# A change to a kernel

A Trainium2 kernel in raw Bass. Each change is traced through the code before it is run; then its result is given, and at the end why.

## The inputs

From the reference program:

~~~python
kernel_name = 'mk_hybrid_d1_jaxref_r8_9868c2'
~~~

The reference program's inputs, by name, type and shape:

~~~text
L0_attn_a_x: float32 [2, 1024, 128]
L0_attn_a_W_query: float32 [128, 128]
L0_attn_a_W_key: float32 [128, 128]
L0_attn_a_W_value: float32 [128, 128]
L0_attn_a_W_proj: float32 [128, 128]
L0_attn_a_b_proj: float32 [128]
L0_attn_b_in_proj_w: float32 [384, 128]
L0_attn_b_in_proj_b: float32 [384]
L0_attn_b_out_w: float32 [128, 128]
L0_attn_b_out_b: float32 [128]
L0_ffn_Wr: float32 [8, 128]
L0_ffn_br: float32 [8]
L0_ffn_Wl1: float32 [8, 128, 512]
L0_ffn_bl1: float32 [8, 512]
L0_ffn_Wl2: float32 [8, 256, 128]
L0_ffn_bl2: float32 [8, 128]
L0_ffn_biases_N: float32 [8]
~~~

## The kernel

This version passes the check below. Parts that the changes do not touch are left out, as marked.

~~~python
from contextlib import ExitStack
import concourse.bass as bass
from concourse import mybir
F32 = mybir.dt.float32
BF16 = mybir.dt.bfloat16
F32R = mybir.dt.float32r
ALU = mybir.AluOpType
ACT = mybir.ActivationFunctionType
AX = mybir.AxisListType
P = 128
BATCH, TOKENS, DIM = 2, 1024, 128
ROLL = 32
TILES = TOKENS // P
QUADS = BATCH * 2
QT = 4
QCOLS = QT * P
EPS = 1e-5
A_HEADS, A_DIM = 16, 8
GROUP = 4
GROUPS = A_HEADS // GROUP
UNITS = BATCH * GROUPS
PARTS = 3
# ... lines 23 to 25 left out
VCOLS = A_DIM + 1
A_SCALE = float(A_DIM) ** -0.5
EXPERTS, HID = 8, 256
B_HEADS, B_DIM, WIN = 8, 16, 64
# ... lines 30 to 34 left out
STEPS = []
# ... lines 36 to 39 left out
N_STEPS = len(STEPS)
# ... lines 41 to 49 left out
RING = 3
# ... lines 51 to 86 left out
ITEMS = [(n, f) for n in range(EXPERTS) for f in range(2)]
# ... lines 88 to 120 left out
class Chain:
    def __init__(self, eng, sem):
        self.eng, self.sem, self.n = eng, sem, 0
    def add(self, ins):
        self.n += 1
        return ins.then_inc(self.sem, 1)
    def settle(self):
        if self.n:
# ... lines 129 to 141 stand in the diff
        xn_t = sb("x_normed_t", [P, BATCH, TOKENS + ROLL])
        ident_s = sb("ident_s", [P, P])
        ident_b = sb("ident_b", [P, P], BF16)
# ... lines 145 to 156 left out
        max_parts = sb("max_parts", [P, PARTS, GROUP, QT], BF16)
        max_t = sb("max_t", [PARTS * GROUP * QT, P], BF16)
        ctx_s = sb("ctx_s", [P, QCOLS])
# ... lines 160 to 166 stand in the diff
        bl2_s = sb("bl2_s", [P, DIM])[:]
        mask_s = sb("mask_s", [P, B_HEADS])[:]
        mask_bias = sb("mask_bias", [P, B_HEADS])[:]
        b_win = sb("b_win", [P, 3 * DIM])
# ... lines 171 to 176 stand in the diff
        q_rows = [region_b[0:SCORE_ROWS, (2 * b) * side:(2 * b + 1) * side]
                  .rearrange("r (c h t) -> r c h t", c=2, h=A_HEADS) for b in range(BATCH)]
        k_rows = [region_b[0:SCORE_ROWS, (2 * b + 1) * side:(2 * b + 2) * side].rearrange("r (h t) -> r h t", h=A_HEADS)
                  for b in range(BATCH)]
        part_s = scratch[:, 0:6, :].rearrange("p a q -> p (a q)").bitcast(BF16)\
            .rearrange("p (s c n q) -> p s c n q", s=2, c=2, n=PARTS)
        rest_s = scratch[:, 6:8, :]
        before = nc.sbuf_bytes_remaining
        w1_hi = sb("w1_hi", [P, EXPERTS, 2 * HID], F32R)
        w1_lo = sb("w1_lo", [P, EXPERTS, 2 * HID], F32R)
        w2_hi = sb("w2_hi", [P, EXPERTS, 2, DIM], F32R)
        w2_lo = sb("w2_lo", [P, EXPERTS, 2, DIM], F32R)
        bl1_s = sb("bl1_s", [P, EXPERTS, 4])[:]
        wr_s = sb("wr_s", [P, EXPERTS])[:]
        br_s = sb("br_s", [P, EXPERTS])[:]
# ... lines 192 to 216 stand in the diff
        b_sum = sb("b_sum", [P, 4, B_HEADS])[:]
        b_rec = sb("b_rec", [P, 4, B_HEADS])[:]
# ... lines 219 to 224 stand in the diff
        s_const = sem("constants_loaded")
        s_wa = sem("attn_a_weights_loaded")
# ... lines 227 to 244 left out
        s_rows = [[sem(f"score_rows_loaded_{b}_{n}") for n in ("first", "rest")] for b in range(BATCH)]
# ... lines 246 to 256 left out
        s_pv = sem("pv_done")
# ... lines 258 to 265 left out
        s_w = sem("late_weights_loaded")
# ... lines 267 to 270 left out
        s_ew = sem("expert_weights_ready")
        s_ew_t = sem("expert_weights_transposed")
        s_ew_c = sem("expert_weights_copied")
# ... lines 274 to 281 stand in the diff
        s_xh = sem("xn_t_high_part")
        s_xl = sem("xn_t_low_part")
# ... lines 284 to 286 left out
        s_wlo = sem("weights_low_part")
        s_down = sem("item_down_done")
# ... lines 289 to 299 left out
        s_bs = sem("b_scores_done")
# ... lines 301 to 318 left out
        def b_banks(c):
            return (MISC, 6) if c == 0 else (0, 1)
        def norm_bank(g):
            return 0 if g in (QUADS, 3 * QUADS) else MISC
        def norm_steps(dve, chain, g):
# ... lines 324 to 342 left out
            for t in range(QT):
                nc.vector.tensor_scalar(xn[:, t, :], xs[:, c * QT + t, :], mv[:, t, 0:1], rstd[:, t:t + 1],
                                        ALU.subtract, ALU.mult).then_inc(s_normed, 1)
# ... lines 346 to 354 left out
        def norm_pe(pe, g, bank=MISC):
            pe.wait_ge(s_normed, QT * (g + 1))
            for t in range(QT):
                ins = nc.tensor.transpose(ps[:, bank, t * P:(t + 1) * P], xn[:, t, :], ident_s[:])
            ins.then_inc(s_norm_t, 1)
        def norm_copy(act, g, r=None, bank=MISC):
            b, col = quad_cols(g % QUADS)
            act.wait_ge(s_norm_t, g + 1)
            if r is not None:
                if r >= 2:
                    act.wait_ge(s_up, 2 * len(ITEMS) * (r - 1))
                nc.scalar.copy(xh[:, r % 2, :], ps[:, bank, :]).then_inc(s_xh, 1)
            nc.scalar.copy(xn_t[:, b, col:col + QCOLS], ps[:, bank, :]).then_inc(s_xt, 1)
            if g < QUADS and g % 2:
                nc.scalar.copy(xn_t[:, b, 0:ROLL], ps[:, MISC, QCOLS - ROLL:QCOLS]).then_inc(s_xt, 1)
# ... lines 370 to 373 left out
        def load_late(sp):
            sp.wait_ge(s_pv, N_STEPS * GROUPS)
            sp.dma_start(scratch[:], wl1.rearrange("n d h -> d n h")).then_inc(s_w1, 16)
            sp.dma_start(bl1_s, bl1_t).then_inc(s_w, 16)
            sp.dma_start(bl2_s[0:EXPERTS, :], bl2).then_inc(s_w, 16)
            sp.dma_start(wr_s, wr_t).then_inc(s_w, 16)
            sp.dma_start(br_s, br.partition_broadcast(P)).then_inc(s_w, 16)
            sp.dma_start(bias_s, biases.partition_broadcast(P)).then_inc(s_w, 16)
            sp.dma_start(order_s, order).then_inc(s_w, 16)
            sp.dma_start(b_win[:], b_in_wt).then_inc(s_w, 16)
            sp.dma_start(b_wout, b_out_wt).then_inc(s_w, 16)
            sp.dma_start(b_bin, b_in_b_t).then_inc(s_w, 16)
# ... lines 386 to 392 stand in the diff
                sp.dma_start(scratch[:, 0:4, :].rearrange("p a (n f d) -> p (a n) f d", n=2, f=2)[:, :, f, :],
                             wl2[:, f * P:(f + 1) * P, :].rearrange("n h d -> h n d")).then_inc(s_w2, 16)
        W_PIECES = EXPERTS + EXPERTS // 2
        def w_piece(m):
            if m < EXPERTS:
                return scratch[:, m, :], w1_hi[:, m, :], w1_lo[:, m, :]
            e = slice(2 * (m - EXPERTS), 2 * (m - EXPERTS) + 2)
            raw = scratch[:, m - EXPERTS, :].rearrange("p (n f d) -> p n f d", n=2, f=2)
            return raw, w2_hi[:, e], w2_lo[:, e]
        def w_piece_at(u, sh):
            s, h = divmod(sh, GROUP)
            plain = [t for t in range(N_STEPS) if t not in DIAG]
# ... lines 405 to 409 left out
        def _(sp):
# ... lines 411 to 413 left out
            sp.dma_start(ident_s[:], ident).then_inc(s_const, 16)
            sp.dma_start(ident_b[:], ident_bf).then_inc(s_const, 16)
# ... lines 416 to 418 left out
            sp.dma_start(bproj_s[:], b_proj.partition_broadcast(P)).then_inc(s_wa, 16)
            for b in range(BATCH):
                sp.dma_start(k_rows[b][PAIR_ROWS:SCORE_ROWS], key_rows).then_inc(s_fixed, 16)
                sp.dma_start(q_rows[b][PAIR_ROWS:MAX_ROWS_FROM].rearrange("r c h t -> r (c h t)"),
                             key_rows[PARTS:2 * PARTS].rearrange("r h t -> r (h t)")).then_inc(s_fixed, 16)
            def store_parts(b):
                for half in range(2):
                    cols = slice(half * QCOLS, (half + 1) * QCOLS)
                    sp.wait_ge(s_part3, 4 * b + 2 * half + 1)
                    for n in range(2 * PARTS - 1):
                        sp.dma_start(q_dram[b, half, :, n], part_s[:, 0, half, n % PARTS, :]).then_inc(s_parts_out, 16)
# ... lines 430 to 432 left out
            def load_rows(b):
                sp.wait_ge(s_parts_out, PARTS_OUT * (b + 1))
                for n, hs in enumerate((slice(0, GROUP), slice(GROUP, A_HEADS))):
                    for i in range(PARTS):
                        rows = slice(i * PARTS * A_DIM, (i + 1) * PARTS * A_DIM)
                        sp.dma_start(k_rows[b][rows, hs, :], k_dram[b].rearrange("h n d t -> (n d) h t")[:, hs, :])\
                            .then_inc(s_rows[b][n], 16)
                        for half in range(2):
                            sp.dma_start(q_rows[b][rows, half, hs, :],
                                         q_dram[b, half].rearrange("h n d t -> (n d) h t")
                                         [i * A_DIM:(i + PARTS) * A_DIM, hs, :]).then_inc(s_rows[b][n], 16)
# ... lines 444 to 446 left out
            for n in range(2 * UNITS):
# ... lines 448 to 454 left out
                    load_w2(sp)
# ... lines 456 to 467 stand in the diff
            chain.add(nc.gpsimd.memset(minus_half[:], -0.5))
# ... lines 469 to 472 left out
            for n in range(2 * QUADS):
# ... lines 474 to 478 left out
                nc.gpsimd.tensor_tensor(p[:, 2, :], rest_s[:, n % 2, :], p[:, 1, :], ALU.subtract).then_inc(s_part3, 1)
            def max_parts_of(u, half):
# ... lines 481 to 496 left out
                nc.gpsimd.tensor_tensor(max_parts[:, 2], max_rest[:], max_parts[:, 1], ALU.subtract).then_inc(s_maxp, 1)
                pool.wait_ge(s_maxp, n + 1)
            def mask_of(u, s):
                d = len(DIAG) * u + DIAG.index(s)
                pool.wait_ge(s_probs, GROUP * (N_STEPS * u + s + 1))
# ... lines 502 to 505 left out
            for u in range(UNITS):
                max_parts_of(u, 1)
                for kind, n in PLAN:
                    if kind == "S2" and n % GROUP == GROUP - 1 and n // GROUP in DIAG:
                        mask_of(u, n // GROUP)
                    if kind == "S2" and u == UNITS - 1 and EARLY.get(n) == "NORM":
                        norm_pool(pool, QUADS)
                    if kind == "S2" and w_piece_at(u, n) is not None:
# ... lines 514 to 516 left out
                        nc.gpsimd.tensor_tensor(lo, raw, hi.bitcast(F32), ALU.subtract).then_inc(s_wlo, 1)
                    if kind == "MAX_NEXT" and u + 1 < UNITS:
                        max_parts_of(u + 1, 0)
            def b_k_mask(c, heads):
# ... lines 521 to 528 stand in the diff
                    if f_index == QUADS - 1 and i - FIRST_K_AT - 2 in (0, 2):
# ... lines 530 to 539 stand in the diff
            pool.wait_ge(s_pv, N_STEPS * UNITS)
            chain.add(nc.gpsimd.memset(b_vbd, 0.0))
            chain.add(nc.gpsimd.tensor_scalar(mask_bias, mask_s, b_bin[:, 1:2], None, ALU.mult))
            chain.add(nc.gpsimd.tensor_scalar(b_bout, b_bout, 2.0, None, ALU.mult))
            chain.settle()
            nc.gpsimd.memset(b_mx, 0.0).then_inc(s_late, 1)
            def moe(g0, r0):
                for c in range(QUADS):
# ... lines 548 to 551 left out
                    some = SECOND_NORM_AT + 2 if last else len(ITEMS)
# ... lines 553 to 564 left out
        def _(act):
            def parts_act(n):
# ... lines 567 to 570 left out
                nc.scalar.copy(p[:, 0, :], ps[:, n % 2, :]).then_inc(s_part1, 1)
            def parts_act2(n):
                act.wait_ge(s_rest, n + 1)
                nc.scalar.copy(part_s[:, n % 2, n // 2 % 2, 1, :], rest_s[:, n % 2, :]).then_inc(s_part2, 1)
# ... lines 575 to 587 left out
            def max_copy(u, half):
# ... lines 589 to 592 left out
                nc.scalar.copy(max_t[:], max_bank(ps)).then_inc(s_maxc, 1)
            def exps(u, sh):
# ... lines 595 to 597 left out
                if k >= 2 and h == 0:
                    act.wait_ge(s_pv, k - 1)
# ... lines 600 to 603 left out
            def ctx_copy(u, half):
                n = 2 * u + half
                act.wait_ge(s_pv, N_STEPS * u + LAST_STEP[half] + 1)
                if n:
                    act.wait_ge(s_ctx_t, n)
                nc.scalar.copy(ctx_s[:], ps[:, 6, :]).then_inc(s_ctx_copied, 1)
            def ctx_finish(b, halves=(0, 1)):
                for k in halves:
# ... lines 612 to 614 left out
                    bank = k if b == 0 else 6
                    nc.scalar.copy(ctx_t[:, k * QCOLS:(k + 1) * QCOLS], ps[:, bank, :]).then_inc(s_ctxf, 1)
                    if k == 0:
                        nc.scalar.copy(ctx_t[:, TOKENS:TOKENS + ROLL], ps[:, bank, 0:ROLL]).then_inc(s_ctxf, 1)
# ... lines 619 to 628 stand in the diff
                    if kind == "S2":
                        exps(u, n)
                        m = w_piece_at(u, n)
                        if m is not None:
                            if m < EXPERTS:
# ... lines 634 to 636 left out
                            raw, hi, _ = w_piece(m)
                            nc.scalar.copy(hi, raw).then_inc(s_whi, 1)
                        early = EARLY.get(n) if u == UNITS - 1 else None
                        if early == "TURN":
                            norm_copy(act, QUADS, 0, 0)
# ... lines 642 to 648 stand in the diff
                        max_copy(u + 1, 0)
                    if kind == "CTX_COPY":
# ... lines 651 to 653 left out
            def b_q_copy(c):
                act.wait_ge(s_bqk, 2 * c + 1)
                if c >= 2:
                    act.wait_ge(s_bs, QT * (c - 1))
                nc.scalar.activation(bq_s[:, c % 2, :], ps[:, b_banks(c)[0], :], ACT.Identity, bias=b_bin[:, 0:1])\
                    .then_inc(s_bq_c, 1)
            def b_k_copy(c):
                act.wait_ge(s_bqk, 2 * c + 2)
                if c:
                    act.wait_ge(s_bkp, len(K_POOL) * c)
# ... lines 664 to 671 stand in the diff
                if k >= 3:
                    act.wait_ge(s_down, k - 2)
                nc.scalar.copy(hid_hi[:, k % 3, :], hidden[:, k % 2, :]).then_inc(s_hi, 1)
            def expert_items(f, pieces):
                for i, (n, half) in enumerate(ITEMS):
# ... lines 677 to 688 stand in the diff
                    nc.scalar.activation(silu_s[:, k % 2, :], ps[:, 2 * (k % 2), :], ACT.Silu,
                                         bias=bl1_s[:, n, half:half + 1]).then_inc(s_silu, 1)
# ... lines 691 to 694 left out
            def y_copy(f):
                act.wait_ge(s_down, len(ITEMS) * (f + 1))
                if f:
                    act.wait_ge(s_y_t, f)
                nc.scalar.copy(y_s, ps[:, 5, :]).then_inc(s_y_c, 1)
# ... lines 700 to 722 left out
            def b_pt_copy(p):
# ... lines 724 to 726 left out
                nc.scalar.copy(b_pt[:, p % 2], ps[:, 4, :].rearrange("p (g q) -> p g q", g=B_PAIRS)).then_inc(s_bpt_c, 1)
            def b_ot_copy(p):
# ... lines 729 to 731 left out
                nc.scalar.copy(b_ot[:, p % 2, :], ps[:, MISC, 0:P]).then_inc(s_bot_c, 1)
            for kind, n in B_PLAN:
# ... lines 734 to 744 left out
                if kind == "O":
                    b_ot_copy(n)
# ... lines 747 to 753 stand in the diff
            chain = Chain(dve, s_dve)
            nc.vector.memset(ps[:, 6, :], 0.0).then_inc(s_ctx_clear, 1)
            for b in range(BATCH):
                for g in (2 * b, 2 * b + 1):
                    norm_dve(dve, chain, g)
                for n in range(4 * b, 4 * b + 4):
# ... lines 760 to 762 left out
                    nc.vector.tensor_tensor(rest_s[:, n % 2, :], ps[:, n % 2, :], part_s[:, n % 2, n // 2 % 2, 0, :],
                                            ALU.subtract).then_inc(s_rest, 1)
# ... lines 765 to 776 left out
            def ctx_norm(u, half):
# ... lines 778 to 789 left out
                nc.vector.tensor_tensor(dst.rearrange("p t (g d) -> p t g d", g=GROUP), v[:, :, :, 0:A_DIM],
                                        ctx_rec[:].unsqueeze(3).to_broadcast([P, QT, GROUP, A_DIM]),
                                        ALU.mult).then_inc(s_ctx_n, 1)
# ... lines 793 to 802 left out
            def x_low_steps(g, r):
# ... lines 804 to 806 left out
                if r >= 2:
                    dve.wait_ge(s_up, 2 * len(ITEMS) * (r - 1))
                nc.vector.tensor_tensor(xl[:, r % 2, :], xn_t[:, b, col:col + QCOLS], xh[:, r % 2, :].bitcast(F32),
                                        ALU.subtract).then_inc(s_xl, 1)
                yield
            def route_steps(g, r, bank=MISC):
                bc = lambda v: v.unsqueeze(2).to_broadcast([P, QT, EXPERTS])
                row = lambda v: v.unsqueeze(1).to_broadcast([P, QT, EXPERTS])
# ... lines 815 to 821 stand in the diff
                                             row(br_s), ALU.add))
                yield
                chain.settle()
                chain.add(nc.vector.tensor_reduce(smax, score, AX.X, ALU.max))
                yield
                chain.settle()
                nc.vector.tensor_tensor(shifted, score, bc(smax), ALU.subtract).then_inc(s_rshift, 1)
                yield
                chain.settle()
                chain.add(nc.vector.tensor_tensor(biased, score, row(bias_s), ALU.add))
                yield
# ... lines 833 to 875 left out
                yield
                chain.settle()
                chain.add(nc.vector.tensor_tensor(wts, e, bc(srec), ALU.mult))
                yield
                chain.settle()
                chain.add(nc.vector.tensor_tensor(wts, wts, sel1, ALU.mult))
                yield
                chain.settle()
                chain.add(nc.vector.tensor_reduce(vsum, wts, AX.X, ALU.add))
                yield
                chain.settle()
# ... lines 887 to 905 stand in the diff
                    pass
            for r in range(N_ROUNDS):
                row_max(0, r)
            for u in range(UNITS):
                for kind, n in PLAN:
                    if kind == "S1" and u + 1 < UNITS:
# ... lines 912 to 916 left out
                    early = EARLY.get(n) if kind == "S2" and u == UNITS - 1 else None
                    if early == "NORM":
                        norm_dve(dve, chain, QUADS)
                    if early == "ROUTER":
                        dve.wait_ge(s_w, W_ALL)
# ... lines 922 to 928 left out
            def low(k):
                dve.wait_ge(s_hi, k + 1)
                if k >= 3:
                    dve.wait_ge(s_down, k - 2)
                nc.vector.tensor_tensor(hid_lo[:, k % 3, :], hidden[:, k % 2, :], hid_hi[:, k % 3, :].bitcast(F32),
                                        ALU.subtract).then_inc(s_lo, 1)
            def b_v(c):
                for k in range(2):
# ... lines 937 to 939 left out
                    for e in range(2):
                        lanes = slice(WIN * e, WIN * (e + 1))
                        src = ps[lanes, b_banks(c)[k], :].rearrange("p (w g e d) -> p w g e d", w=4, g=B_PAIRS, e=2)[:, :, :, e, :]
# ... lines 943 to 946 left out
            def b_k_mask(c, heads):
# ... lines 948 to 955 stand in the diff
                    for steps, first, count in between:
                        if i >= first:
                            for _ in range(count):
                                if next(steps, "end") == "end":
                                    break
                for i, (n, half) in enumerate(ITEMS):
                    k = len(ITEMS) * f + i
                    dve.wait_ge(s_silu, k + 1)
                    dve.wait_ge(s_up, 2 * k + 2)
                    if k >= 2:
                        dve.wait_ge(s_hid, k - 1)
                    nc.vector.scalar_tensor_tensor(out=gated[:, k % 2, :], in0=ps[:, 2 * (k % 2) + 1, :],
                                                   scalar=bl1_s[:, n, 2 + half:3 + half], in1=silu_s[:, k % 2, :],
                                                   op0=ALU.add, op1=ALU.mult).then_inc(s_gate, 1)
# ... lines 970 to 1006 left out
            def b_shift(p, take):
                dve.wait_ge(s_bs, p + 1)
# ... lines 1009 to 1015 left out
                nc.vector.tensor_tensor(b_p[:, p % 3], s, b_mx[:, p % 2].unsqueeze(2).to_broadcast([P, B_HEADS, WIN]),
                                        ALU.subtract).then_inc(s_bshift, 1)
# ... lines 1018 to 1028 left out
            def b_norm(p):
# ... lines 1030 to 1033 left out
                nc.vector.tensor_tensor(b_o[:, p % 2, :].rearrange("p (h d) -> p h d", h=B_HEADS),
                                        ps[:, 6, 0:DIM].rearrange("p (h d) -> p h d", h=B_HEADS),
                                        b_rec[:, p % 4].unsqueeze(2).to_broadcast([P, B_HEADS, B_DIM]),
                                        ALU.mult).then_inc(s_bo_n, 1)
# ... lines 1038 to 1078 left out
        def _(pe):
# ... lines 1080 to 1082 left out
            for b in range(BATCH):
# ... lines 1084 to 1088 left out
                for k in range(2):
# ... lines 1090 to 1098 left out
                    for t in range(QT):
                        ins = nc.tensor.matmul(ps[:, 2 + c % 2, t * P:(t + 1) * P], cols[:, t * P:(t + 1) * P],
                                               wa[:, 2, :], start=True, stop=True)
                    ins.then_inc(s_v_psum, 1)
            pe.wait_ge(s_v, QUADS)
            pe.wait_ge(s_ones, 1)
            def score_queries(u, r):
# ... lines 1106 to 1114 left out
                ins = nc.tensor.matmul(ps[:, n % RING, 0:w],
# ... lines 1116 to 1118 left out
                if diagonal:
                    ins = nc.tensor.matmul(ps[:, n % RING, w - P:w], ident_b[:], causal_s[:], start=False, stop=True)
                ins.then_inc(s_s1, 1)
# ... lines 1122 to 1146 left out
            def weigh_values(u, s):
                c, j, q, w = STEPS[s]
                b, hg = divmod(u, GROUPS)
                pe.wait_ge(s_probs, GROUP * (N_STEPS * u + s + 1))
# ... lines 1151 to 1154 left out
                for h in range(GROUP):
                    ins = nc.tensor.matmul(ps[32 * h:32 * h + VCOLS, 6, q - c * QCOLS:q - c * QCOLS + w],
                                           v_s[:, b * TILES + j, hg * GROUP + h, :], probs[:, s % 2, h, 0:w],
                                           start=(j == 0), stop=(j == 4 * c + 3))
                ins.then_inc(s_pv, 1)
            def turn_ctx(u, half):
# ... lines 1161 to 1166 left out
                else:
                    pe.wait_ge(s_maxc, min(2 * u + 3, 2 * UNITS))
                for t in range(QT):
                    ins = nc.tensor.transpose(ps[:, MISC, t * P:(t + 1) * P], ctx_s[:, t * P:(t + 1) * P], ident_s[:])
                ins.then_inc(s_ctx_t, 1)
            def turn_context(b, k, bank):
                for t in range(QT):
                    ins = nc.tensor.transpose(ps[:, bank, t * P:(t + 1) * P], ctx_tok[:, k * QT + t, :], ident_s[:])
                ins.then_inc(s_ctxf_t, 1)
            def project_context(b, k, bank):
                for t in range(QT):
                    col = ROLL + (k * QT + t) * P
                    ins = nc.tensor.matmul(ps[:, bank, t * P:(t + 1) * P], ctx_t[:, col:col + P], wa[:, 3, :],
                                           start=True, stop=True)
                ins.then_inc(s_proj, 1)
# ... lines 1182 to 1204 left out
            def router(g, r, bank=MISC):
                b, col = quad_cols(g % QUADS)
                pe.wait_ge(s_xt, xt_count(g))
                for t in range(QT):
# ... lines 1209 to 1225 stand in the diff
                if r == HALF_ROUNDS + RING:
                    turn_max(0, 0)
            for u in range(UNITS):
                for kind, n in PLAN:
                    if kind == "S1" and u + 1 < UNITS:
# ... lines 1231 to 1237 left out
                    if kind == "MAX_NEXT" and u + 1 < UNITS:
# ... lines 1239 to 1243 left out
                    early = EARLY.get(n) if kind == "S2" and u == UNITS - 1 else None
                    if early == "TURN":
                        norm_pe(pe, QUADS, 0)
                    if early == "ROUTER":
# ... lines 1248 to 1254 stand in the diff
                    finish_batch_0()
            def products(dst, w_hi, w_lo, v_hi, v_lo, start, stop):
                nc.tensor.matmul(dst, w_lo, v_hi, start=start, stop=False)
# ... lines 1258 to 1264 stand in the diff
                    n, half = ITEMS[i]
                    pe.wait_ge(s_lo, k + 1)
                    products(ps[:, 5, :], w2_hi[:, n, half, :], w2_lo[:, n, half, :], hid_hi[:, k % 3, :],
# ... lines 1268 to 1278 stand in the diff
                        h = s * HID + half * P
                        products(ps[:, 2 * (k % 2) + s, :], w1_hi[:, n, h:h + P], w1_lo[:, n, h:h + P],
                                 xh[:, f % 2, :], xl[:, f % 2, :], True, True).then_inc(s_up, 1)
                    if i == DOWN_LAG:
# ... lines 1283 to 1286 left out
                        nc.tensor.matmul(ps[:, 5, :], bl2_s[0:EXPERTS, :], ew_t[0:EXPERTS, f % 2, :], start=True, stop=False)
# ... lines 1288 to 1299 left out
            def b_qk(c):
# ... lines 1301 to 1306 left out
                for s in range(2):
                    nc.tensor.matmul(ps[:, b_banks(c)[s], :], b_win[:, s * DIM:(s + 1) * DIM],
                                     xn_t[:, b, col:col + QCOLS], start=True, stop=True).then_inc(s_bqk, 1)
            def b_v(c):
                b, col = quad_cols(c)
                for k in range(2):
# ... lines 1313 to 1317 left out
                    for w in range(4):
                        at_col = col + (4 * k + w) * WIN
                        for e in range(2):
                            ins = nc.tensor.matmul(ps[WIN * e:WIN * (e + 1), b_banks(c)[k], w * P:(w + 1) * P],
                                                   xn_t[:, b, at_col:at_col + WIN], b_win[:, 2 * DIM:3 * DIM],
                                                   start=True, stop=True)
                    ins.then_inc(s_bv, 1)
            def finish_y(f):
                pe.wait_ge(s_y_c, f + 1)
# ... lines 1327 to 1333 stand in the diff
            def moe(g0, r0):
                for c in range(QUADS):
                    pieces = {}
                    if c + 1 < QUADS:
                        pieces = {TURN_AT: lambda c=c: norm_pe_after(pe, g0 + c + 1, r0 + c),
                                  ROUTE_AT - 1: lambda c=c: router(g0 + c + 1, r0 + c + 1),
                                  WEIGHTS_AT: lambda c=c: turn_weights(g0 + c + 1, r0 + c + 1)}
                    elif g0 == QUADS:
                        pieces = {TURN_AT: lambda c=c: norm_pe_after(pe, g0 + c + 1, r0 + c),
# ... lines 1343 to 1349 stand in the diff
            def scores(p):
                c, t = divmod(p, QT)
# ... lines 1352 to 1357 left out
                    pe.wait_ge(s_bshift, p - 1)
                for e in range(2):
# ... lines 1360 to 1366 stand in the diff
                if p:
                    pe.wait_ge(s_bpt_c, p)
                for g2 in range(B_PAIRS):
                    ins = nc.tensor.transpose(ps[:, 4, g2 * P:(g2 + 1) * P],
                                              b_p[:, p % 3, 2 * g2:2 * g2 + 2, :].rearrange("p h k -> p (h k)"), ident_s[:])
                ins.then_inc(s_bpt, 1)
            def weigh(p):
# ... lines 1374 to 1378 left out
                for g2 in range(B_PAIRS):
                    for e in range(2):
                        ins = nc.tensor.matmul(ps[WIN * e:WIN * (e + 1), 6, g2 * 32:(g2 + 1) * 32],
                                               b_pt[:, p % 2, g2, WIN * e:WIN * (e + 1)], b_vbd[:, c % 2, 2 * t + e, g2, :],
                                               start=True, stop=True)
                ins.then_inc(s_bo, 1)
            def turn_out(p, free):
# ... lines 1386 to 1389 left out
                nc.tensor.transpose(ps[:, MISC, 0:P], b_o[:, p % 2, :], ident_s[:]).then_inc(s_bot, 1)
# ... lines 1391 to 1398 left out
            for kind, n in B_PLAN:
# ... lines 1400 to 1420 left out
                    out_proj(n)
# ... lines 1422 to 1433 stand in the diff
        bits = np.ascontiguousarray(a, np.float32).view(np.uint32)
        return ((bits + 0x7FFF + ((bits >> 16) & 1)) >> 16).astype(np.uint16)
    def split(a):
        parts = []
        for _ in range(PARTS):
            parts.append(bf(a))
            a = a - (parts[-1].astype(np.uint32) << 16).view(np.float32)
        return np.stack(parts)
    slopes = (np.float32(2.0) ** (np.float32(-8.0) * np.arange(1, A_HEADS + 1, dtype=np.float32) / A_HEADS)).astype(np.float32)
# ... lines 1443 to 1457 stand in the diff
    import numpy as np
    import concourse.bacc as bacc
    from concourse.bass_utils import run_bass_kernel_spmd
    a = {k: np.asarray(v) for k, v in inputs.items()}
    bl1 = a["L0_ffn_bl1"]
    arrays = {
# ... lines 1464 to 1466 left out
        "b_in_b_t": a["L0_attn_b_in_proj_b"].reshape(3, P).T,
# ... lines 1468 to 1483 left out
~~~

## The check

Each version is built for the chip and then run in the instruction-level simulator with its race detector on. The run must end, and the outputs must be finite and agree with the reference within bounds. A version can fail by a data race, a semaphore race, a deadlock, NaN or inf, wrong values, a read of memory that it has not written, or a refusal by the build. The simulator fills memory that was never written with NaN and refuses most reads of bytes that still belong to an earlier tile.

## Change 1, to the kernel above

~~~diff
--- before.py
+++ after.py
@@ -129,13 +129,14 @@
             self.eng.wait_ge(self.sem, self.n)
 def build(nc, x, w_q, w_k, w_v, w_proj, b_proj, b_in_wt, b_in_b, b_in_b_t, b_out_wt, b_out_b,
           wr_t, br, wl1, bl1_t, wl2, bl2, biases, ident, ident_bf, causal, key_rows,
-          expert_rows, head_mask, order, out):
+          head_mask, order, out):
     with ExitStack() as ctx:
         def sb(name, shape, dt=F32):
             return ctx.enter_context(nc.sbuf_tensor(name, shape, dt))
         def sem(name):
             return ctx.enter_context(nc.semaphore(name))
         q_dram = nc.dram_tensor("q_parts", [BATCH, 2, A_HEADS, 2 * PARTS - 1, A_DIM, QCOLS], BF16).ap()
+        ew_dram = nc.dram_tensor("expert_weights", [2, EXPERTS, QCOLS], F32).ap()
         k_dram = nc.dram_tensor("k_parts", [BATCH, A_HEADS, PARTS, A_DIM, TOKENS], BF16).ap()
         xs = sb("x_rolled", [P, BATCH * TILES, DIM])
         xn = sb("x_normed", [P, QT, DIM])
@@ -160,7 +161,6 @@
         ctx_rec = sb("ctx_rec", [P, QT, GROUP])
         ctx_tok = sb("ctx_tok", [P, TILES, DIM])
         ctx_t = sb("ctx_t", [P, TOKENS + ROLL])
-        exp_rows = sb("exp_rows", [PARTS * EXPERTS, EXPERTS, P], BF16)
         b_wout = sb("b_wout", [P, DIM])[:]
         b_bv = sb("b_bv", [P, DIM])[:]
         b_bout = sb("b_bout", [P, DIM])[:]
@@ -171,6 +171,7 @@
         with ExitStack() as early:
             region = early.enter_context(nc.sbuf_tensor("stacked_q_k", [P, BATCH, A_HEADS * TOKENS], F32))
             probs = early.enter_context(nc.sbuf_tensor("probs", [P, 2, GROUP, QCOLS], F32))
+            scratch_from = nc.sbuf_bytes_remaining
             scratch = early.enter_context(nc.sbuf_tensor("scratch", [P, 8, QCOLS], F32))
         region_b = region[:].rearrange("p b w -> p (b w)").bitcast(BF16)
         side = A_HEADS * TOKENS
@@ -192,25 +193,21 @@
         bias_s = sb("bias_s", [P, EXPERTS])[:]
         order_s = sb("order_s", [P, EXPERTS])[:]
         b_bin = sb("b_bin", [P, 3])[:]
-        r_s = [sb(f"route_{n}", [P, QT, EXPERTS])[:] for n in range(10)]
+        r_s = [sb(f"route_{n}", [P, QT, EXPERTS])[:] for n in range(9)]
         route_sums = sb("route_sums", [P, 9, QT])
         r_m = [route_sums[:, n] for n in range(9)]
-        ew_parts = sb("ew_parts", [P, QT, PARTS, EXPERTS], BF16)[:]
-        ew_rows = sb("ew_rows", [P, 2, QCOLS], BF16)[:]
         ew_t = sb("ew_t", [EXPERTS, 2, QCOLS])
         xh = sb("xn_t_hi", [P, 2, QCOLS], F32R)
         xl = sb("xn_t_lo", [P, 2, QCOLS], F32R)
         assert before - nc.sbuf_bytes_remaining <= 4 * A_HEADS * TOKENS
         silu_s = sb("silu", [P, 2, QCOLS])[:]
         gated = sb("gated", [P, 2, QCOLS])[:]
-        ew_wide = sb("ew_wide", [P, 2, QCOLS])[:]
         hidden = sb("hidden", [P, 2, QCOLS])[:]
         hid_hi = sb("hidden_hi", [P, 3, QCOLS], F32R)
         hid_lo = sb("hidden_lo", [P, 3, QCOLS], F32R)
         y_s = sb("y_s", [P, QCOLS])[:]
         bq_s = sb("bq_s", [P, 2, QCOLS])[:]
         bk1_s = sb("bk1_s", [P, QCOLS])[:]
-        bk_s = sb("bk_s", [P, 2, B_HEADS, QCOLS])[:]
         b_vbd = sb("b_vbd", [P, 2, WINS_PER_QUAD, B_PAIRS, 2 * B_DIM])[:]
         b_p = sb("b_p", [P, 3, B_HEADS, WIN])[:]
         b_mx = sb("b_mx", [P, 2, B_HEADS])[:]
@@ -219,6 +216,11 @@
         b_pt = sb("b_pt", [P, 2, B_PAIRS, P])[:]
         b_o = sb("b_o", [P, 2, DIM])[:]
         b_ot = sb("b_ot", [P, 2, P])[:]
+        wide_1 = sb("wide_or_masked_1", [P, EXPERTS, QCOLS])
+        sb("unused", [P, (nc.sbuf_bytes_remaining - scratch_from) // 4])
+        wide_0 = sb("wide_or_masked_0", [P, EXPERTS, QCOLS])
+        ew_wide = (wide_0, wide_1)
+        bk_s = (wide_0, wide_1)
         ps = ctx.enter_context(nc.psum_tensor("ps", [P, 8, QCOLS], F32))
         MISC = 7
         s_x = sem("x_loaded")
@@ -274,8 +276,8 @@
         s_up = sem("item_up_done")
         s_silu = sem("item_silu_done")
         s_gate = sem("item_gated")
-        s_wide = sem("expert_weight_spread")
-        s_wide_c = sem("expert_weight_copied")
+        s_ew_dram = sem("expert_weights_in_dram")
+        s_wide = [[sem(f"expert_weights_spread_{a}_{n}") for n in range(EXPERTS // 2)] for a in range(2)]
         s_hid = sem("item_hidden_ready")
         s_hi = sem("item_hidden_high_part")
         s_lo = sem("item_hidden_low_part")
@@ -386,7 +388,6 @@
             sp.dma_start(b_bv, b_in_b[2 * DIM:3 * DIM].partition_broadcast(P)).then_inc(s_w, 16)
             sp.dma_start(b_bout, b_out_b.partition_broadcast(P)).then_inc(s_w, 16)
             sp.dma_start(mask_s, head_mask).then_inc(s_w, 16)
-            sp.dma_start(exp_rows[:], expert_rows).then_inc(s_w, 16)
         def load_w2(sp):
             sp.wait_ge(s_wlo, 4)
             for f in range(2):
@@ -456,12 +457,28 @@
                 sp.wait_ge(s_maxc, n + 1)
                 sp.dma_start(q_rows[b][MAX_ROWS_FROM:SCORE_ROWS, half, hg * GROUP:(hg + 1) * GROUP, :]
                              .rearrange("r h (t q) -> r (h t) q", q=P), max_t[:]).then_inc(s_maxd, 16)
+            for r in range(2 * QUADS):
+                sp.wait_ge(s_ew_c, r + 1)
+                sp.dma_start(ew_dram[r % 2], ew_t[:, r % 2, :]).then_inc(s_ew_dram, 16)
+                if r == 0:
+                    sp.wait_ge(s_wlo, W_PIECES)
+                if r == 1:
+                    sp.wait_ge(s_pv, N_STEPS * UNITS)
+                if r >= 2:
+                    sp.wait_ge(s_hid, len(ITEMS) * (r - 1))
+                if r >= QUADS:
+                    sp.wait_ge(s_bs, QT * min(r - 1, QUADS))
+                sp.wait_ge(s_ew_dram, 16 * (r + 1))
+                for n in range(EXPERTS // 2):
+                    e = slice(2 * n, 2 * n + 2)
+                    sp.dma_start(ew_wide[r % 2][:, e, :], ew_dram[r % 2, e].partition_broadcast(P))\
+                        .then_inc(s_wide[r % 2][n], 16)
             sp.wait_ge(s_added, 3 * QUADS)
             for b in range(BATCH):
                 for src, dst in rolled(out, b):
                     sp.dma_start(dst, src).then_inc(s_out, 16)
             sp.wait_ge(s_out, 96)
-        W_ALL = 16 * 13
+        W_ALL = 16 * 12
         @block.gpsimd
         def _(pool):
             chain = Chain(pool, s_pool)
@@ -521,8 +538,10 @@
                 pool.wait_ge(s_bk1, c + 1)
                 if c >= 2:
                     pool.wait_ge(s_bs, QT * (c - 1))
+                else:
+                    pool.wait_ge(s_hid, len(ITEMS) * (QUADS - 1 + c))
                 for h in heads:
-                    nc.gpsimd.tensor_scalar(bk_s[:, c % 2, h, :], bk1_s, mask_s[:, h:h + 1], None, ALU.mult)\
+                    nc.gpsimd.tensor_scalar(bk_s[c % 2][:, h, :], bk1_s, mask_s[:, h:h + 1], None, ALU.mult)\
                         .then_inc(s_bkp, 1)
             def expert_items(f_index, items):
                 for i in items:
@@ -530,10 +549,10 @@
                         b_k_mask(0, [K_POOL[(i - FIRST_K_AT - 2) // 2]])
                     k = len(ITEMS) * f_index + i
                     pool.wait_ge(s_gate, k + 1)
-                    pool.wait_ge(s_wide_c, k // 2 + 1)
+                    pool.wait_ge(s_wide[f_index % 2][i // 4], 16 * (f_index // 2 + 1))
                     if k >= 2:
                         pool.wait_ge(s_lo, k - 1)
-                    nc.gpsimd.tensor_tensor(hidden[:, k % 2, :], gated[:, k % 2, :], ew_wide[:, (k // 2) % 2, :],
+                    nc.gpsimd.tensor_tensor(hidden[:, k % 2, :], gated[:, k % 2, :], ew_wide[f_index % 2][:, i // 2, :],
                                             ALU.mult).then_inc(s_hid, 1)
             pool.wait_ge(s_w, W_ALL)
             pool.wait_ge(s_wlo, W_PIECES)
@@ -619,10 +638,12 @@
             def router_exp(g, r):
                 act.wait_ge(s_rshift, r + 1)
                 nc.scalar.activation(r_s[5], r_s[4], ACT.Exp).then_inc(s_rexp, 1)
-            def ew_copy(r, banks=(MISC, MISC - 1)):
+            def ew_copy(r, bank=6):
                 act.wait_ge(s_ew_t, r + 1)
-                nc.scalar.copy(ew_rows[0:PARTS * EXPERTS, r % 2, :], ew_bank(ps, banks[0])).then_inc(s_ew_c, 1)
-                nc.scalar.copy(ew_t[0:EXPERTS, r % 2, :], ps[0:EXPERTS, banks[1], :]).then_inc(s_ew_c, 1)
+                if r >= 2:
+                    act.wait_ge(s_ew_dram, 16 * (r - 1))
+                    act.wait_ge(s_down, len(ITEMS) * (r - 2) + 1)
+                nc.scalar.copy(ew_t[0:EXPERTS, r % 2, :], ps[0:EXPERTS, bank, :]).then_inc(s_ew_c, 1)
             max_copy(0, 0)
             for u in range(UNITS):
                 for kind, n in PLAN:
@@ -642,7 +663,7 @@
                         if early == "ROUTER_EXP":
                             router_exp(QUADS, 0)
                         if early == "WEIGHTS":
-                            ew_copy(0, (0, 1))
+                            ew_copy(0, 1)
                     if kind == "MAX":
                         max_copy(u, 1)
                     if kind == "MAX_NEXT" and u + 1 < UNITS:
@@ -664,8 +685,10 @@
                     act.wait_ge(s_bkd, len(K_DVE) * c)
                 nc.scalar.activation(bk1_s, ps[:, b_banks(c)[1], :], ACT.Identity, bias=b_bin[:, 1:2]).then_inc(s_bk1, 1)
             def b_k_mask(c, heads):
+                if c < 2:
+                    act.wait_ge(s_hid, len(ITEMS) * (QUADS - 1 + c))
                 for h in heads:
-                    nc.scalar.activation(bk_s[:, c % 2, h, :], ps[:, b_banks(c)[1], :], ACT.Identity,
+                    nc.scalar.activation(bk_s[c % 2][:, h, :], ps[:, b_banks(c)[1], :], ACT.Identity,
                                          bias=mask_bias[:, h:h + 1], scale=mask_s[:, h:h + 1]).then_inc(s_bk_c, 1)
             def high(k):
                 act.wait_ge(s_hid, k + 1)
@@ -677,12 +700,6 @@
                     k = len(ITEMS) * f + i
                     if i == DOWN_LAG and f % QUADS:
                         y_copy(f - 1)
-                    if half == 0:
-                        e = k // 2
-                        act.wait_ge(s_wide, e + 1)
-                        if e >= 2:
-                            act.wait_ge(s_hid, 2 * (e - 1))
-                        nc.scalar.copy(ew_wide[:, e % 2, :], ps[:, 4, :]).then_inc(s_wide_c, 1)
                     act.wait_ge(s_up, 2 * k + 1)
                     if k >= 2:
                         act.wait_ge(s_gate, k - 1)
@@ -747,7 +764,7 @@
                 if kind == "ROUTER_EXP":
                     router_exp(3 * QUADS, QUADS)
                 if kind == "WEIGHTS":
-                    ew_copy(QUADS, (0, 1))
+                    ew_copy(QUADS, 1)
             moe(3 * QUADS, QUADS)
         @block.vector
         def _(dve):
@@ -815,7 +832,7 @@
                 dve.wait_ge(s_router, r + 1)
                 if r:
                     dve.wait_ge(s_ew_t, r)
-                score, biased, t0, sel1, shifted, e, sel2, t1, wts, rest = r_s[:10]
+                score, biased, t0, sel1, shifted, e, sel2, t1, wts = r_s[:9]
                 m1, x1, m2, x2, smax, ssum, srec, vsum, vrec = r_m[:9]
                 chain.settle()
                 chain.add(nc.vector.tensor_tensor(score, ps[:, bank, 0:QT * EXPERTS].rearrange("p (t n) -> p t n", t=QT),
@@ -887,19 +904,7 @@
                 chain.add(nc.vector.reciprocal(vrec, vsum))
                 yield
                 chain.settle()
-                chain.add(nc.vector.tensor_tensor(wts, wts, bc(vrec), ALU.mult))
-                yield
-                chain.settle()
-                chain.add(nc.vector.tensor_copy(ew_parts[:, :, 0, :], wts))
-                yield
-                chain.settle()
-                chain.add(nc.vector.tensor_tensor(rest, wts, ew_parts[:, :, 0, :], ALU.subtract))
-                yield
-                chain.settle()
-                chain.add(nc.vector.tensor_copy(ew_parts[:, :, 1, :], rest))
-                yield
-                chain.settle()
-                nc.vector.tensor_tensor(ew_parts[:, :, 2, :], rest, ew_parts[:, :, 1, :], ALU.subtract).then_inc(s_ew, 1)
+                nc.vector.tensor_tensor(wts, wts, bc(vrec), ALU.mult).then_inc(s_ew, 1)
                 yield
             def route(g, r, bank=MISC):
                 for _ in route_steps(g, r, bank):
@@ -948,8 +953,10 @@
                 dve.wait_ge(s_bk1, c + 1)
                 if c >= 2:
                     dve.wait_ge(s_bs, QT * (c - 1))
+                else:
+                    dve.wait_ge(s_hid, len(ITEMS) * (QUADS - 1 + c))
                 for h in heads:
-                    nc.vector.tensor_scalar(bk_s[:, c % 2, h, :], bk1_s, mask_s[:, h:h + 1], None, ALU.mult)\
+                    nc.vector.tensor_scalar(bk_s[c % 2][:, h, :], bk1_s, mask_s[:, h:h + 1], None, ALU.mult)\
                         .then_inc(s_bkd, 1)
             def expert_items(f, between):
                 def take(i):
@@ -1209,17 +1216,14 @@
                     ins = nc.tensor.matmul(ps[:, bank, t * EXPERTS:(t + 1) * EXPERTS],
                                            xn_t[:, b, col + t * P:col + (t + 1) * P], wr_s, start=True, stop=True)
                 ins.then_inc(s_router, 1)
-            def turn_weights(g, r, banks=(MISC, MISC - 1)):
+            def turn_weights(g, r, bank=6):
                 pe.wait_ge(s_ew, r + 1)
-                rows = ew_bank(ps, banks[0])
-                for t in range(QT):
-                    nc.tensor.transpose(rows[:, t * P:(t + 1) * P], ew_parts[:, t].rearrange("p q n -> p (q n)"), ident_b[:])
                 if r == 1:
                     pe.wait_ge(s_proj_read, 4)
                 if r > QUADS or 2 <= r < QUADS:
                     pe.wait_ge(s_added, max(r - 1, QUADS) + QUADS if r >= QUADS else r - 1)
                 for t in range(QT):
-                    ins = nc.tensor.transpose(ps[0:EXPERTS, banks[1], t * P:(t + 1) * P], r_s[8][:, t, :], ident_s[:])
+                    ins = nc.tensor.transpose(ps[0:EXPERTS, bank, t * P:(t + 1) * P], r_s[8][:, t, :], ident_s[:])
                 ins.then_inc(s_ew_t, 1)
             for r in range(N_ROUNDS):
                 score_queries(0, r)
@@ -1248,7 +1252,7 @@
                         pe.wait_ge(s_w, W_ALL)
                         router(QUADS, 0, 1)
                     if early == "WEIGHTS":
-                        turn_weights(QUADS, 0, (0, 1))
+                        turn_weights(QUADS, 0, 1)
                 if u % GROUPS == GROUPS - 1:
                     turn_ctx(u, 1)
                 if u == GROUPS - 1:
@@ -1258,7 +1262,7 @@
                 nc.tensor.matmul(dst, w_hi, v_lo, start=False, stop=False)
                 return nc.tensor.matmul(dst, w_hi, v_hi, start=False, stop=stop)
             def expert_items(f, pieces):
-                pe.wait_ge(s_ew_c, 2 * (f + 1))
+                pe.wait_ge(s_ew_c, f + 1)
                 pe.wait_ge(s_xl, f + 1)
                 def down(k):
                     i = k % len(ITEMS)
@@ -1268,11 +1272,6 @@
                              hid_lo[:, k % 3, :], False, i == len(ITEMS) - 1).then_inc(s_down, 1)
                 for i, (n, half) in enumerate(ITEMS):
                     k = len(ITEMS) * f + i
-                    if half == 0:
-                        if k:
-                            pe.wait_ge(s_wide_c, k // 2)
-                        nc.tensor.matmul(ps[:, 4, :], exp_rows[:, n, :], ew_rows[0:PARTS * EXPERTS, f % 2, :],
-                                         start=True, stop=True).then_inc(s_wide, 1)
                     if k >= 2:
                         pe.wait_ge(s_gate, k - 1)
                     for s in range(2):
@@ -1327,7 +1326,7 @@
                 if f == QUADS - 1:
                     pe.wait_ge(s_bv_c, 16)
                 if f % QUADS < QUADS - 1:
-                    pe.wait_ge(s_ew_c, 2 * (f + 2))
+                    pe.wait_ge(s_ew_c, f + 2)
                 for t in range(QT):
                     ins = nc.tensor.transpose(ps[:, 6, t * P:(t + 1) * P], y_s[:, t * P:(t + 1) * P], ident_s[:])
                 ins.then_inc(s_y_t, 1)
@@ -1343,7 +1342,7 @@
                                   FIRST_QK_AT: lambda: b_qk(0), FIRST_V_AT: lambda: b_v(0)}
                     expert_items(r0 + c, pieces)
             def norm_pe_after(pe, g, r):
-                pe.wait_ge(s_ew_c, 2 * (r + 1))
+                pe.wait_ge(s_ew_c, r + 1)
                 norm_pe(pe, g)
             pe.wait_ge(s_late, 1)
             moe(QUADS, 0)
@@ -1360,7 +1359,7 @@
                     w = 2 * t + e
                     ins = nc.tensor.matmul(ps[WIN * e:WIN * (e + 1), 2 + p % 2, :],
                                            bq_s[:, c % 2, w * WIN:(w + 1) * WIN],
-                                           bk_s[:, c % 2, :, w * WIN:(w + 1) * WIN], start=True, stop=True)
+                                           bk_s[c % 2][:, :, w * WIN:(w + 1) * WIN], start=True, stop=True)
                 ins.then_inc(s_bs, 1)
             def turn_probs(p):
                 pe.wait_ge(s_bexp, p + 1)
@@ -1422,12 +1421,10 @@
                 if kind == "ROUTER":
                     router(3 * QUADS, QUADS, 0)
                 if kind == "WEIGHTS":
-                    turn_weights(3 * QUADS, QUADS, (0, 1))
+                    turn_weights(3 * QUADS, QUADS, 1)
             moe(3 * QUADS, QUADS)
 def max_bank(ps):
     return ps[0:PARTS * GROUP * QT, 7, 0:P // 2].bitcast(BF16)
-def ew_bank(ps, bank):
-    return ps[0:PARTS * EXPERTS, bank, 0:QCOLS // 2].bitcast(BF16)
 def constants():
     import numpy as np
     def bf(a):
@@ -1443,15 +1440,12 @@
     slope_pos = slopes[:, None] * np.arange(TOKENS, dtype=np.float32)[None, :]
     key_rows = np.concatenate([split(slope_pos), bf(np.ones((PARTS, A_HEADS, TOKENS)))])
     causal = bf(np.where(np.arange(P)[None, :] > np.arange(P)[:, None], NEG_BIG, 0.0))
-    rows = np.zeros((PARTS, EXPERTS, EXPERTS, P))
-    for n in range(EXPERTS):
-        rows[:, n, n, :] = 1
     mask = np.zeros((P, B_HEADS), np.float32)
     for h in range(B_HEADS):
         mask[h * B_DIM:(h + 1) * B_DIM, h] = 1
     return {
         "ident": np.eye(P, dtype=np.float32), "ident_bf": bf(np.eye(P)), "causal": causal,
-        "key_rows": key_rows, "expert_rows": bf(rows.reshape(PARTS * EXPERTS, EXPERTS, P)), "head_mask": mask,
+        "key_rows": key_rows, "head_mask": mask,
         "order": np.tile(np.arange(EXPERTS, 0, -1, dtype=np.float32), (P, 1)),
     }
 def kernel(**inputs):
~~~

### Trace

1. Hunks in order.
- `build` drops `expert_rows` and adds `ew_dram` [2,8,512] F32.
- `exp_rows` goes. `scratch_from` is recorded before `scratch`.
- `r_s` has 9 tiles. `ew_parts`, `ew_rows`, the old `ew_wide` and the old `bk_s` go.
- `wide_1`, `unused` and `wide_0` are added; `ew_wide` and `bk_s` both name the pair.
- `s_wide` becomes a 2x4 array, `s_ew_dram` is new, `s_wide_c` goes.
- SP loses one `s_w` load (`W_ALL` 16*12) and gains a loop of eight store-and-broadcast rounds.
- Pool, ACT and DVE `b_k_mask` gain an `s_hid` wait; Pool items wait on `s_wide`.
- `ew_copy` makes one copy and one increment, from bank 6 or 1. ACT's copy from bank 4 goes.
- `route_steps` ends at `wts` with `s_ew`. `turn_weights` keeps only the fp32 transposes. PE loses the bank 4 matmul, and `s_ew_c` waits are halved.
- `ew_bank` and the constant rows go.

2. Space and placement. The early block is region 131072, probs 16384 and scratch 16384 bytes, so scratch is at offset 147456 and ends at 163840. The late tensors from `w1_hi` to `xl` are 49152 of weights, 12288 for `ew_t`, `xh`, `xl`, and about 1564 of small ones, near 63000. The assert bound is 65536 and the sum shrank, since 2048 + 192 + 128 went. From `silu_s` to `bk1_s` is 32768. `b_vbd` 8192 (8 windows, 4 pairs), `b_p` 6144, small ones 320, `b_pt` 4096, `b_o` and `b_ot` 2048 make about 53570. `wide_1` therefore lies at about 116600 to 133000, and `unused` is about 14500 bytes, positive. `wide_0` starts at `scratch_from` and ends where scratch ended. The peak does not grow, and `exp_rows` frees 2048 more.

3. What do the two tiles overlay? `wide_0` is exactly scratch. Its last users are the weight pieces: ACT writes `hi` from `raw`, Pool computes `lo` from `raw` and `hi`. Broadcast 0 follows `sp.wait_ge(s_wlo, W_PIECES)`, 12 of 12. The `lo` instruction reads `hi`, so the ACT read is behind it; that exact wait is in left-out lines 514 to 516. `wide_1` overlays the tail of region b=1 and the start of probs. Broadcast 1 follows `s_pv >= N_STEPS * UNITS`. Matmuls complete in program order on PE, so all score reads are also finished. No remaining early reader is found.

4. `s_w` count. `load_late` now has bl1, bl2, wr, br, bias, order, b_win, b_wout, b_bin, b_bv, b_bout, mask: twelve. `16 * 12` matches.

5. SP loop by hand.
- r=0: `s_ew_c` 1, store to `ew_dram[0]`, `s_wlo` 12, `s_ew_dram` 16, four broadcasts.
- r=1: `s_ew_c` 2, store, `s_pv`, `s_ew_dram` 32, broadcasts to `wide_1`.
- r=2: `s_hid` 16, so round 0 no longer reads `wide_0`.
- r=3: `s_hid` 32.
- r=4: `s_hid` 48 and `s_bs` 12.
- r=7: `s_hid` 96 and `s_bs` 16.

Only one store is in flight on `s_ew_dram`, because each is awaited at 16(r+1). The DRAM read thus follows the full increment, as the Trainium skill's DMA page demands for a dependent DMA.

6. Does Pool wait for the right slice? Item i uses expert i//2, and DMA n carries experts 2n and 2n+1, so i//4 is n. Round f=0 waits 16, f=2 waits 32, f=6 waits 64. Broadcast f is the (f//2+1)th on that semaphore. Its successor two rounds later is issued after all `s_hid` of round f, hence after Pool passed the wait. Two broadcasts never mix on one semaphore.

7. Store r overwrites `ew_dram[r%2]`, which broadcast r-2 reads. SP waits only for `s_ew_c >= r+1` here. Can the reads of n=1..3 be unfinished? For r=2 and 3, `ew_copy(r)` follows `s_ew_t` r+1, and PE's `turn_weights` waits for `s_added` 1 and 2. A finished y of round r-2 needs all its downs, hence all its hidden items, hence every `s_wide` of that round. For r=5, 6, 7 the wait is 8, 9, 10, which covers rounds 3, 4, 5. For r=4 there is no `s_added` wait. But PE reaches `B_PLAN` after round 3, whose ups need gates, and gates of round 3 need `s_hid` beyond 48. Ordered in every case.

8. `ew_t[:, r%2]` is overwritten by `ew_copy(r)`. Its readers are store r-2 and the `bl2_s` matmul of round r-2. `s_ew_dram >= 16*(r-1)` covers the store. `s_down >= 16*(r-2)+1` is the first down, and the bias matmul with `start=True` opens that bank 5 group ahead of it. For r=4: 48 and 33, both reached before the second moe starts. No cycle arises.

9. `bk_s` sharing. c=0 masks run in round 3 into `wide_0`, while round 3 reads `wide_1`. They wait for `s_hid` 16*3 = 48, the end of round 2. In Pool's own queue this was met earlier, so it cannot stall itself. c=1 waits 64, the end of round 3; `b_banks(1)` is (0, 1), the banks of the ups, and only `b_qk(0)` is placed in the moe, so c=1 belongs to `B_PLAN`. c=2 and 3 keep the `s_bs` waits. Broadcast 4 follows `s_bs` 12, past c=2's scores; broadcast 5 follows 16, past c=3. Neither mask write nor score read meets a broadcast.

10. Could SP deadlock? Broadcast 1 needs `s_ew_c` 2, from `turn_weights(1)` inside round 0. Round 0 needs only broadcast 0. Broadcast 4 needs B scores, which need nothing from SP. Output DMAs come last and wait for `s_added` 12. The chain ends.

11. PSUM. Early: `router(QUADS, 0, 1)` writes bank 1, DVE reads it before `s_ew`, PE then transposes into bank 1. `expert_items` waits `s_ew_c` f+1 before the ups reach bank 1. In the moe, bank 6 is shared with y: `turn_weights` waits `s_added`, and `finish_y` waits `s_ew_c` f+2. Bank 7 no longer holds weights, and `norm_pe_after` waits r+1, after the router's result was read.

12. The removed block took `s_wide_c` and an ACT wait on `s_hid`. Ups still wait `s_gate`, silu waits `s_gate` k-1, hidden waits `s_lo`, and hid_hi waits `s_down`. Each tile keeps its own guard. `r_s[8]` is rewritten only after `s_ew_t >= r`.

13. Operands. `ew_dram[r % 2, e].partition_broadcast(P)` is [128,2,512], equal to the destination, same dtype, SP queue; a source may repeat. The score matmul's moving operand stays [128,8,64] fp32. Semaphores grow by seven; the full total stands in left-out lines. Values are copied fp32 unchanged, so accuracy does not fall. Whether a left-out line still waits for a doubled `s_ew_c` or names `rest` cannot be seen.

14. Weighing: no fault was found. The riskiest new access is the broadcast into `wide_0` over live scratch in round 0, closed by `sp.wait_ge(s_wlo, W_PIECES)`; next is the overwrite of `ew_dram`, closed by the `s_added` chain. The forecast is a pass.

Verdict before the run: it passes the check (chance of passing: 83 in 100).

### Result

The version passed the check.

## Why change 1 passed

A near version failed with a semaphore race:

~~~text
SemaphoreRace: SP (I-220) increments semaphore 164:expert_weight_spread_7 from 16 to 32 and is not ordered after Pool (I-718)'s wait for it >= 16, which can be met by SP (I-208) (incremented it to 16) and also by this update: on hardware the wait may pass after either.
~~~

From that version to this one:

~~~diff
--- before.py
+++ after.py
@@ -278,5 +278,5 @@
         s_gate = sem("item_gated")
         s_ew_dram = sem("expert_weights_in_dram")
-        s_wide = [sem(f"expert_weight_spread_{n}") for n in range(EXPERTS)]
+        s_wide = [[sem(f"expert_weights_spread_{a}_{n}") for n in range(EXPERTS // 2)] for a in range(2)]
         s_hid = sem("item_hidden_ready")
         s_hi = sem("item_hidden_high_part")
@@ -470,6 +470,8 @@
                     sp.wait_ge(s_bs, QT * min(r - 1, QUADS))
                 sp.wait_ge(s_ew_dram, 16 * (r + 1))
-                for n in range(EXPERTS):
-                    sp.dma_start(ew_wide[r % 2][:, n, :], ew_dram[r % 2, n].partition_broadcast(P)).then_inc(s_wide[n], 16)
+                for n in range(EXPERTS // 2):
+                    e = slice(2 * n, 2 * n + 2)
+                    sp.dma_start(ew_wide[r % 2][:, e, :], ew_dram[r % 2, e].partition_broadcast(P))\
+                        .then_inc(s_wide[r % 2][n], 16)
             sp.wait_ge(s_added, 3 * QUADS)
             for b in range(BATCH):
@@ -548,5 +550,5 @@
                     k = len(ITEMS) * f_index + i
                     pool.wait_ge(s_gate, k + 1)
-                    pool.wait_ge(s_wide[i // 2], 16 * (f_index + 1))
+                    pool.wait_ge(s_wide[f_index % 2][i // 4], 16 * (f_index // 2 + 1))
                     if k >= 2:
                         pool.wait_ge(s_lo, k - 1)
~~~

The easiest thing to break was the count that tells Pool a broadcast has landed. SP issues broadcast 1 after `s_ew_c` 2, `s_pv` and `s_ew_dram` 32, and the printed lines show none of these ordered after Pool's last items of round 0. In the near version both rounds incremented `s_wide[n]`. The message shows SP I-220 taking `expert_weight_spread_7` from 16 to 32 with nothing ordering it after Pool I-718's wait for 16, which I-208 was meant to meet. I-208 is likely round 0's load of expert 7, and I-220 round 1's.

The passing version gives each parity its own semaphores: `.then_inc(s_wide[r % 2][n], 16)` against `pool.wait_ge(s_wide[f_index % 2][i // 4], 16 * (f_index // 2 + 1))`. The next increment of the same semaphore comes at r = f + 2, behind `sp.wait_ge(s_hid, len(ITEMS) * (r - 1))`. That is 16(f + 1), reached only after Pool has passed every wait of round f.

The deciding rule, that a wait must not be satisfiable by an unordered later increment, comes from the message. The Trainium skill's DMA page gives the chip's reason: each engine adds its own 1, so two DMAs in flight on one semaphore can fill a count before either has fully landed. The near version was not run on a chip.

The trace in hindsight. The forecast was right, and step 6 decided it: broadcast f + 2 follows all of round f's `s_hid`, with counts 16, 32 and 64 for f = 0, 2 and 6. Step 14 ranked `wide_0` and `ew_dram` as riskiest instead.

Step 10 is false in "B scores, which need nothing from SP". The masks for c = 0 and 1 wait for `s_hid` 48 and 64, which need broadcasts 2 and 3. SP issues those before broadcast 4, so no cycle forms.

Step 3's order behind ACT's `raw` read rests on left-out lines. The result settles step 13's open doubts in the simulator: no unseen line with a stale `s_ew_c` count or `rest` made the run fail, and seven more semaphores fit.

To carry over. When DMAs into two alternating buffers signal Pool by semaphore, check that the next increment of each semaphore is ordered after the consumer has passed its earlier wait, or after the increments which that wait counts; if only the DMA two rounds later is so ordered, giving each buffer its own semaphores repairs it.
